# A change to a kernel

A Trainium2 kernel in raw Bass. Each change is traced through the code before it is run; then its result is given, and at the end why.

## The inputs

From the reference program:

~~~python
kernel_name = 'mk_perceiver_d2_seqx_r4_526a19'
~~~

The reference program's inputs, by name, type and shape:

~~~text
x: float32 [16, 64, 256]
ctx_1024: float32 [16, 256, 256]
fside_BxSxS2_0: float32 [16, 64, 256]
mask_BxSxS2_ik1: int32 [16, 64, 256]
L0_xattn_wq_k: float32 [256, 256]
L0_xattn_wq_b: float32 [256]
L0_xattn_wk_k: float32 [256, 256]
L0_xattn_wk_b: float32 [256]
L0_xattn_wv_k: float32 [256, 256]
L0_xattn_wv_b: float32 [256]
L0_xattn_wo_k: float32 [256, 256]
L0_xattn_wo_b: float32 [256]
L0_attn_Wq: float32 [256, 256]
L0_attn_bq: float32 [256]
L0_attn_Wk: float32 [256, 256]
L0_attn_bk: float32 [256]
L0_attn_Wv: float32 [256, 256]
L0_attn_bv: float32 [256]
L0_attn_Wr: float32 [256, 512]
L0_attn_br: float32 [512]
L0_attn_Wo: float32 [256, 256]
L0_attn_bo: float32 [256]
L0_ffn_gate_w: float32 [8, 256]
L0_ffn_gate_b: float32 [8]
L0_ffn_expert_w: float32 [8, 256, 256]
L0_ffn_expert_b: float32 [8, 256]
L1_xattn_W_q: float32 [256, 256]
L1_xattn_b_q: float32 [256]
L1_xattn_W_k: float32 [256, 256]
L1_xattn_b_k: float32 [256]
L1_xattn_W_v: float32 [256, 256]
L1_xattn_b_v: float32 [256]
L1_xattn_W_o: float32 [256, 256]
L1_xattn_b_o: float32 [256]
L1_attn_a_params: float32 [128]
L1_attn_B_w: float32 [256, 256]
L1_attn_C_w: float32 [256, 256]
L1_attn_D: float32 [256]
L1_ffn_norm1_w: float32 [256]
L1_ffn_Wq: float32 [256, 256]
L1_ffn_Wk: float32 [256, 64]
L1_ffn_Wv: float32 [256, 64]
L1_ffn_Wo: float32 [256, 256]
L1_ffn_norm2_w: float32 [256]
L1_ffn_router_w: float32 [256, 8]
L1_ffn_router_b: float32 [8]
L1_ffn_W1: float32 [8, 256, 1024]
L1_ffn_b1: float32 [8, 1024]
L1_ffn_W2: float32 [8, 256, 1024]
L1_ffn_b2: float32 [8, 1024]
L1_ffn_W3: float32 [8, 1024, 256]
L1_ffn_b3: float32 [8, 256]
~~~

## The kernel

This version passes the check below. Parts that the changes do not touch are left out, as marked.

~~~python
from contextlib import ExitStack
import numpy as np
import concourse.bass as bass
from concourse import mybir
F32 = mybir.dt.float32
F16 = mybir.dt.float16
I32 = mybir.dt.int32
U32 = mybir.dt.uint32
ALU = mybir.AluOpType
ACT = mybir.ActivationFunctionType
AX = mybir.AxisListType
P = 128
SEQS, SEQ, D = 16, 64, 256
KEYS = 256
TOKENS = SEQS * SEQ
TILES = TOKENS // P
DC = D // P
HEADS, DH = 16, 16
PAIRS = HEADS // 2
ROT = 32
EXPERTS = 8
FF = 1024
# ... lines 23 to 25 left out
PIECE = 512
PIECES = DC * 2 * FF // PIECE + FT * D // PIECE
# ... lines 28 to 41 stand in the diff
    "ffn": {"gate_w": 16, "gate_b": 8, "we": 4096, "be": 16},
    "xa1": {"wq": 512, "wk": 512, "wv": 512, "wo": 512, "bq": 2, "bk": 2, "bv": D, "bo": D},
# ... lines 44 to 50 stand in the diff
    def __init__(self, sem, base):
        self.sem, self.base = sem, base
def hold(eng, signal, n):
    if isinstance(n, int) and n <= 0:
        return
    eng.wait_ge(signal.sem, n + (signal.base + CREDIT))
# ... lines 57 to 71 left out
        self.eng, self.sem, self.n = eng, sem, 0
    def link(self, ins):
        ins.then_inc(self.sem, 1)
        self.n += 1
        self.eng.wait_ge(self.sem, self.n)
    def mark(self, ins):
        ins.then_inc(self.sem, 1)
        self.n += 1
    def join(self):
        self.eng.wait_ge(self.sem, self.n)
    def restart(self):
        if self.n:
            self.join()
            self.eng.sem_clear(self.sem)
            self.n = 0
def build(nc, t):
    ctx = ExitStack()
    with ctx:
        def sb(name, cols, dt=F32):
            return ctx.enter_context(nc.sbuf_tensor(name, [P, cols], dt))
        def sem(name):
            return ctx.enter_context(nc.semaphore(name))
        W = {}
        arena = sb("arena", RING * PIECES * PIECE)
        taken = 0
        for pack, fields in PACKS.items():
# ... lines 98 to 110 left out
        ident = W["const"]["ident"]
# ... lines 112 to 115 left out
        xn = sb("xn", D)
# ... lines 117 to 121 left out
        half = sb("half", 3)
        junk = sb("junk", D)
        probs = sb("probs", 2 * PAIRS * KEYS)
        pt = sb("pt", 2 * PAIRS * 2 * P)
        ctx_t = sb("ctx_t", 2 * DC * KEYS)
# ... lines 127 to 130 left out
        kbuf = sb("kbuf", 4 * 1024, F16)
        vbuf = sb("vbuf", 4 * 512, F16)
        qbuf = sb("qbuf", 4 * 2048, F16)
# ... lines 134 to 139 left out
        k32, q32 = kbuf[:, :].bitcast(F32), qbuf[:, :].bitcast(F32)[:, 0:512]
        v32, pt32 = vbuf[:, :].bitcast(F32), pt
        spare = qbuf[:, :].bitcast(F32)
# ... lines 143 to 156 left out
        xs = sb("xs", 2 * DC * P)
# ... lines 158 to 166 left out
        blocks, keys, turns = q32, k32[:, 0:256], k32[:, 512:1024]
# ... lines 168 to 172 left out
        hot = sb("hot", TILES * EXPERTS)
        hot2 = sb("hot2", TILES * EXPERTS)
# ... lines 175 to 177 left out
        ones = sb("ones", P)
        half_ident = sb("half_ident", P, F16)
        two = sb("two", 1)
        wb = sb("wb", DC * D)
        cg = sb("cg", DC * D)
# ... lines 183 to 190 left out
        rot2 = sb("rot2", 2 * D)
        vsum = rot
        comb = sb("comb", TILES * EXPERTS)
        combT = gateT
        wgt = sb("wgt", TILES * 4)
        ring = [arena[:, i * PIECES * PIECE:(i + 1) * PIECES * PIECE].bitcast(F16).rearrange("p (j n) -> p j n", j=PIECES)
                for i in range(RING)]
# ... lines 198 to 216 stand in the diff
        AB = ps[:, 2048:3072]
# ... lines 218 to 224 stand in the diff
            out = {}
# ... lines 226 to 242 left out
        G = {
            "ln": signals(rows_turned),
            "xa0": signals({**cross_counts, "weighted": 2 * SEQS, **each(8 * SEQS, "masked powered"), "negated": SEQS}),
            "sa": signals({**inner_counts, **each(TILES, "r_projected r_taken biased")}),
            "ffn": signals({**rows_turned, **each(TILES, "projected resid"), "expert": 16 * CHUNKS,
                            "relued": 16 * CHUNKS, "added": 14 * CHUNKS}),
# ... lines 249 to 269 left out
        routed, placed, ranked, scattered = sem("routed"), sem("placed"), sem("ranked"), sem("scattered")
        weights_in = [sem(f"weights_in{s}") for s in range(RING)]
        weights_ready, biases_in = sem("weights_ready"), sem("biases_in")
        rows_in = [sem(f"rows_in{s}") for s in range(AHEAD)]
        rows_turned_, x_taken, hidden_done, silued, gated_done = (
# ... lines 275 to 290 stand in the diff
        def value_slot(st, i):
            return tile(v32, i % 4) if st == "la" else v32[:, (i % 2) * 512:(i % 2) * 512 + D]
# ... lines 293 to 296 left out
        XA1_PIECES = 2 * INNER_STEPS + 2 * (TILES + 1)
# ... lines 298 to 304 stand in the diff
                sp.sem_inc(counter, CREDIT)
# ... lines 306 to 308 left out
            for name in ("const", "xa0"):
                sp.dma_start(W[name]["whole"], t[name]).then_inc(loaded[name][0], 16)
            def load_context(st, b):
                hold(sp, G[st]["c_split"], b - 1)
                sp.sem_inc(sp_passed, 1)
                src = t["ctx"][bass.ds(b, 1), :, :].rearrange("b p n -> (b p) n")
                sp.dma_start(contexts[b % 2], src).then_inc(ctx_loaded[b % 2], 16)
            def load_gp_turned(b):
                hold(sp, G["xa0"]["pt_dve"], 2 * b - 2)
                sp.sem_inc(sp_passed, 1)
                src = t["gp_turned"][bass.ds(b, 1), :, :].rearrange("b p n -> (b p) n")
# ... lines 320 to 345 left out
            for name in ("xa1", "la", "moe"):
                sp.dma_start(W[name]["whole"], t[name]).then_inc(loaded[name][0], 16)
# ... lines 348 to 359 left out
            for b in range(2):
# ... lines 361 to 367 stand in the diff
                pass_piece(c)
            for k in range(XA1_STEPS):
                if k == 0:
                    load_context("xa1", 2)
                if k + 3 < SEQS:
# ... lines 373 to 378 stand in the diff
                sp.dma_start(ring[e % RING], w_parts[e * PIECES:(e + 1) * PIECES, :, :].rearrange("j p n -> p j n"))\
                  .then_inc(weights_in[e % RING], 16)
            for s in range(2):
                sp.wait_ge(piece_stored[s], 16 * EXPERTS * PIECES // 2)
# ... lines 383 to 393 stand in the diff
                hold(sp, G["blocks"]["summed"], before)
                sp.sem_inc(sp_passed, 1)
# ... lines 396 to 405 stand in the diff
            def turn_rows(g, h):
# ... lines 407 to 426 left out
                last.then_inc(g["projected"].sem, 1)
# ... lines 428 to 555 left out
                    last.then_inc(g["projected"].sem, 1)
# ... lines 557 to 685 left out
                    last.then_inc(g["projected"].sem, 1)
# ... lines 687 to 791 left out
                    last.then_inc(g["projected"].sem, 1)
# ... lines 793 to 833 left out
                    last.then_inc(g["summed"].sem, 1)
# ... lines 835 to 845 left out
                    last.then_inc(g["projected"].sem, 1)
# ... lines 847 to 863 left out
                        turn_rope(k - 4)
# ... lines 865 to 889 stand in the diff
                if b >= 1:
                    pe.wait_ge(x_taken, b)
# ... lines 892 to 897 stand in the diff
                at = pe.value_load(place_of[0:1, b:b + 1], min_val=0, max_val=(RING - 1) * 2 * PIECES * PIECE)
                return e, weight_cols[:, bass.ds(at, 2 * PIECES * PIECE)]
            def hidden(b, e, weights):
                pe.wait_ge(chosen_, b + 1)
                if b >= 1:
                    pe.wait_ge(silued, 2 * b)
# ... lines 904 to 910 stand in the diff
                for j in range(4):
                    bank = S[:, j * 512:(j + 1) * 512]
                    for k in range(DC):
                        hi, lo = (block_x[:, b % 2, (2 * part + k) * P:(2 * part + k + 1) * P] for part in range(2))
                        o = (k * 4 + j) * 2 * PIECE
                        w_hi, w_lo = weights[:, o:o + PIECE], weights[:, o + PIECE:o + 2 * PIECE]
# ... lines 917 to 919 left out
                    if j % 2 == 1:
                        last.then_inc(hidden_done, 1)
            def turn_hidden(b):
                for hf in range(2):
                    pe.wait_ge(gated_done, 2 * b + hf + 1)
# ... lines 925 to 955 stand in the diff
                    down(b - 2, held[b - 2][1])
        @block.scalar
        def _(act):
# ... lines 959 to 963 left out
            def copy_turned(g, h):
                hold(act, g["turned"], h + 1)
                act.activation(XT[:, :, bass.ts(h, P)], C[:, 0:256].rearrange("p (c n) -> p c n", c=DC), ACT.Copy)\
                   .then_inc(g["xt"].sem, 1)
# ... lines 968 to 1040 left out
            def inner(st, scale):
# ... lines 1042 to 1059 left out
                def copy_rows(i):
                    hold(act, g["turned"], i + 1)
# ... lines 1062 to 1068 stand in the diff
                    hold(act, g["rstd"], i)
# ... lines 1070 to 1140 left out
            if "la" in RUN:
                inner("la", LA_SCALE)
# ... lines 1143 to 1171 stand in the diff
                    for hf in range(2):
                        if b >= 1:
# ... lines 1174 to 1179 stand in the diff
                        if b >= 3:
                            hold(act, G["blocks"]["summed"], b - 2)
                        r = slice(hf * 512, (hf + 1) * 512)
                        act.activation(hid[:, (b - 1) % 2, 0, r], AB[:, r], ACT.Copy).then_inc(hid_hi, 1)
# ... lines 1184 to 1186 left out
        def _(pool):
            chain = Chain(pool, pool_chain)
            for i, value in enumerate((-0.5, LN_EPS, RMS_EPS)):
                pool.memset(half[:, i:i + 1], value).then_inc(made, 1)
            pool.memset(ones[:, :], 1.0).then_inc(made, 1)
            pool.wait_ge(made, 4)
# ... lines 1193 to 1198 stand in the diff
                pool.tensor_tensor(out, temp, half[:, 0:1], ALU.pow).then_inc(g[signal].sem, 1)
# ... lines 1200 to 1242 left out
                    pool.tensor_tensor(lo, contexts[b % 2], hi, ALU.subtract).then_inc(g["c_split"].sem, 1)
# ... lines 1244 to 1294 left out
            def inner(st):
                g, w, prev = G[st], W[st], G[PREV[st]]
                pool.wait_ge(*loaded[st])
                for k in range(INNER_STEPS):
# ... lines 1299 to 1301 left out
                    if live(k, 3, TILES):
                        if st == "sa":
                            root_of_variance(g, k - 3)
                        else:
                            inverse_root(g, k - 3, 2, mv[:, 0:1], "squared", "rstd", rstd2[:, (k - 3) % 2:(k - 3) % 2 + 1])
                            pool.tensor_tensor(tile(x, k - 3), tile(x, k - 3), tile(xn_all, k - 3), ALU.add)\
                                .then_inc(g["summed_up"].sem, 1)
# ... lines 1309 to 1315 stand in the diff
                    else:
# ... lines 1317 to 1323 left out
            if "sa" in RUN:
                inner("sa")
                pool.wait_ge(*loaded["xa1"])
# ... lines 1327 to 1416 left out
            pool.wait_ge(cleared, 16)
            pool.wait_ge(routed, 3)
# ... lines 1419 to 1432 stand in the diff
            K = W["const"]
# ... lines 1434 to 1442 left out
            def add_output(g, h, src):
# ... lines 1444 to 1446 left out
                dve.tensor_tensor(tile(x, h), src, tile(x, h), ALU.add).then_inc(g["resid"].sem, 1)
# ... lines 1448 to 1641 left out
                        chain.mark(dve.tensor_scalar(part, both[b][:, :, 0, :], K["par_x"][:, 0:1], None, ALU.mult))
# ... lines 1643 to 1694 left out
            def by_tile(v):
                return v.rearrange("p (t e) -> p t e", e=8)
            def tiles_of(row):
                return row.unsqueeze(1).broadcast_to([P, TILES, 8])
# ... lines 1699 to 1718 left out
                    chain.mark(dve.tensor_tensor(by_tile(dst[:, :]), tiles_of(K["iota"][:, 0:8]),
                                                 by_tile(topf[:, :])[:, :, rank:rank + 1].broadcast_to([P, TILES, 8]),
                                                 ALU.is_equal))
# ... lines 1722 to 1743 left out
                    dve.tensor_tensor(total, total, relu[:, a % 4, :], ALU.add).then_inc(g["added"].sem, 1)
# ... lines 1745 to 1770 left out
            if "ssm" in RUN:
# ... lines 1772 to 1789 left out
                for k in range(TILES + 3):
                    if live(k, 3, TILES):
                        i = k - 3
                        hold(dve, g["rstd"], i + 1)
                        dve.tensor_scalar(tile(xn_all, i), tile(x, i), mv_pair[:, 2 * (i % 4):2 * (i % 4) + 1],
                                          rstd_pair[:, i % 4:i % 4 + 1], ALU.subtract, ALU.mult).then_inc(g["normed"].sem, 1)
# ... lines 1796 to 1806 left out
                    if live(k, 2, TILES):
                        i = k - 2
                        add_output(g, i, S[:, 1024 + (i % 2) * 512:1024 + (i % 2) * 512 + D])
# ... lines 1810 to 1815 stand in the diff
            dve.wait_ge(*loaded["moe"])
            dve.wait_ge(prep_mm, 6)
            chain.link(dve.tensor_tensor(by_tile(logit[:, :]), by_tile(S[:, 768:832]), tiles_of(w["router_b"]), ALU.add))
# ... lines 1819 to 1827 left out
            tops, found = by_tile(top[:, :]), by_tile(topf[:, :])
            for rank, dst in ((0, hot), (1, hot2)):
# ... lines 1830 to 1849 stand in the diff
            chain.link(dve.tensor_scalar(owners, owners, float(EXPERTS - 1), None, ALU.min))
# ... lines 1851 to 1853 left out
            chain.link(dve.tensor_scalar(sixth, owners, float(2 * RING), -RING * slot_cols, ALU.is_ge, ALU.mult))
# ... lines 1855 to 1904 stand in the diff
                        dve.wait_ge(silued, 2 * b + hf + 1)
# ... lines 1906 to 1914 stand in the diff
                        if b >= 3:
# ... lines 1916 to 1939 stand in the diff
    p = np.arange(P)
    c = {"ident": np.eye(P)}
    par = (p[:, None] // DH) % 2 == np.arange(2)[None, :]
    c["par_x"] = par
# ... lines 1944 to 1950 stand in the diff
    c["halves"] = (p % 32)[:, None] // EXPERTS == np.arange(2)[None, :]
# ... lines 1952 to 1954 left out
    half = D // 2
# ... lines 1956 to 1973 left out
def pack(name, parts):
    fields = PACKS[name]
    return np.ascontiguousarray(np.concatenate(
        [np.asarray(parts[f]).reshape(P, fields[f]).astype(np.float32, copy=False) for f in fields], axis=1))
def lay_out(v):
# ... lines 1979 to 1996 left out
    by_tile = lambda r: r.reshape(-1, 2, 4, 2, ROT).transpose(0, 1, 3, 2, 4).reshape(-1, 4 * P)
# ... lines 1998 to 2010 left out
    wk = f["Wk"].reshape(D, 4, DH)[:, groups].reshape(D, D)
# ... lines 2012 to 2024 stand in the diff
        .reshape(EXPERTS * PIECES, P, PIECE)
    return {n: np.ascontiguousarray(a) for n, a in out.items()}
def program(nc, arrays):
# ... lines 2028 to 2037 stand in the diff
    from concourse.bass_utils import run_bass_kernel_spmd as run
    nc = bacc.Bacc("TRN2", target_bir_lowering=False, num_devices=1)
# ... lines 2040 to 2044 stand in the diff
~~~

## The check

Each version is built for the chip and then run in the instruction-level simulator with its race detector on. The run must end, and the outputs must be finite and agree with the reference within bounds. A version can fail by a data race, a semaphore race, a deadlock, NaN or inf, wrong values, a read of memory that it has not written, or a refusal by the build. The simulator fills memory that was never written with NaN and refuses most reads of bytes that still belong to an earlier tile.

## Change 1, to the kernel above

~~~diff
--- before.py
+++ after.py
@@ -28,14 +28,16 @@
 BLOCK = 128
 BLOCKS = (2 * TOKENS + EXPERTS * (BLOCK - 1)) // BLOCK
 RING = 3
-AHEAD = 8
+AHEAD = 7
+FAST = 3
+ROW = D + 4
 LN_EPS, RMS_EPS = 1e-5, 1e-6
 CREDIT = 1
 BIG = 3.0e38
 INNER_STEPS = TILES + 4
 SA_SCALE, LA_SCALE = (DH + ROT) ** -0.5, DH ** -0.5
 PACKS = {
-    "const": {"ident": P, "par_x": 2, "par_s": 2, "par_o": 32, "iota": 24, "causal": SEQ, "tri": P, "cos": P, "sin": P,
+    "const": {"ident": P, "par_x": 2, "par_s": 2, "par_o": 32, "iota": P, "ids": TILES, "junk": 1, "causal": SEQ, "tri": P, "cos": P, "sin": P,
               "before": P, "steps": 8, "lane": 1, "halves": 2},
     "xa0": {"wq": 512, "wk": 512, "wv": 512, "wo": 512, "bq": 2, "bk": 2, "bv": D, "bo": D},
     "sa": {"wq": 512, "wk": 512, "wr": 1024, "wv": 512, "wo": 512, "bq": 4, "bk": 2, "br": 4, "bv": D, "bo": D},
@@ -44,7 +46,7 @@
     "ssm": {"bw": 512, "ct": 512, "a": 1, "d": DC},
     "four": {"fwd": 512, "inv": 512, "sines": P},
     "la": {"wq": 512, "wk": 512, "wv": 512, "wo": 512, "norm1": D, "norm2": D},
-    "moe": {"router_w": 16, "router_b": 8, "b3": D},
+    "moe": {"router_w": 16, "router_b": 8},
 }
 STAGED = ("xa0", "sa", "ffn", "xa1", "ssm", "four", "la")
 class Signal:
@@ -198,19 +200,29 @@
         weight_cols = arena[:, :].bitcast(F16)
         piece_in = sb("piece_in", 2 * PIECE)
         piece_out = sb("piece_out", 4 * PIECE, F16)
-        row_parts = [probs[:, o:o + 1024].bitcast(F16) for o in (1024, 3072)]
+        half_before, half_ones = sb("half_before", P, F16), sb("half_ones", P, F16)
+        row_regions = [probs[:, 1024:1804], probs[:, 3072:3852], pt[:, 3072:3852]]
+        def row_part(i):
+            at = i // 3 * ROW
+            return row_regions[i % 3][:, at:at + ROW]
         slots, owner = neg[:, 64:64 + 2 * TILES].bitcast(U32), neg[:, 0:24].bitcast(I32)
         place_of, ends_of = neg[:, 24:48].bitcast(I32), neg[:, 48:56].bitcast(I32)
-        block_rows = qbuf[:, 4096:4096 + AHEAD * 2 * D].rearrange("p (s n) -> p s n", s=AHEAD)
+        block_in = spare[:, 2048:2048 + AHEAD * ROW].rearrange("p (s n) -> p s n", s=AHEAD)
+        block_rows = qbuf[:, 4096:4096 + AHEAD * 2 * ROW].rearrange("p (s n) -> p s n", s=AHEAD)
+        row_tags = block_in[:, :, D:D + 4]
         block_x = qbuf[:, 2048:2048 + 2 * 512].rearrange("p (s n) -> p s n", s=2)
         gated = ctx_t
-        hidden_rows = probs[:, 0:2 * FF].rearrange("p (s n) -> p s n", s=2)
+        hidden_rows = [probs[:, o:o + FF] for o in (0, 2048)]
+        one_hot = [b[:, :].bitcast(F16).rearrange("p (t n) -> p t n", n=BLOCK) for b in (xs, rot2, wb)]
         hid = pt[:, :].bitcast(F16)[:, 0:4 * FF].rearrange("p (s a n) -> p s a n", s=2, a=2)
-        choice = vbuf[:, 1024:1024 + 2 * BLOCK].rearrange("p (s n) -> p s n", s=2)
-        bias_rows, bias_rest, biases = qbuf[:, 0:512], probs[:, 2048:2560], probs[:, 2560:3072]
+        choice = vbuf[:, 1024:1024 + 4 * BLOCK].rearrange("p (s n) -> p s n", s=4)
+        bias_rows, bias_rest, biases = cg[:, :].bitcast(F16)[:, 0:768], probs[:, 2048:2816], ctx_t[:, 0:768]
         block_out = vbuf[:, :].bitcast(F32)[:, 0:2 * D].rearrange("p (s n) -> p s n", s=2)
-        fetched = pt[:, :].rearrange("p (s n) -> p s n", n=D)
         route = kbuf[:, :].bitcast(F32)[:, 64:704]
+        tags = k32[:, 736:768].rearrange("p (t n) -> p t n", n=4)
+        row_weight, is_first, is_empty = k32[:, 768:772], k32[:, 772:773], k32[:, 773:774]
+        row_of = k32[:, 776:780].bitcast(U32)
+        near = [k32[:, 784 + i * 8:792 + i * 8] for i in range(5)]
         owners = route[:, 96:120]
         ps = ctx.enter_context(nc.psum_tensor("ps", [P, 8 * 512], F32))
         S = ps[:, 0:2048]
@@ -218,7 +230,7 @@
         M = ps[:, 3072:3584]
         C = ps[:, 3584:4096]
         sums = [ps[:, o:o + D] for o in (3072, 3584)]
-        turned_rows = M[:, 0:256].bitcast(F16)
+        turned_rows, gathered = M[:, 0:256].bitcast(F16), M
         block_sums = C[:, 0:D]
         shared = {}
         def signals(counts):
@@ -275,16 +287,14 @@
             sem(n) for n in ("block_turned", "block_x", "block_hidden", "block_silu", "block_gated"))
         biases_split, chosen_, h_turned, hid_hi, hid_lo, out_taken = (
             sem(n) for n in ("biases_split", "block_chosen", "block_h_turned", "block_hid_hi", "block_hid_lo", "block_taken"))
-        out_stored = [sem(f"out_stored{s}") for s in range(2)]
-        fetch_done = [sem(f"fetch_done{s}") for s in range(TILES)]
-        finished, cleared = sem("finished"), sem("cleared")
+        x_stored, prepared, added, hot_ready = (sem(n) for n in ("x_stored", "row_prepared", "rows_added", "hot_ready"))
+        cleared = sem("cleared")
         dve_chain, pool_chain = sem("dve_chain"), sem("pool_chain")
         dve_passed, pool_passed, act_passed, sp_passed = (sem(e + "_passed") for e in ("dve", "pool", "act", "sp"))
         made = sem("made")
         prep_mm, prep_dve, prep_act = sem("prep_mm"), sem("prep_dve"), sem("prep_act")
         tables, logits_taken = sem("tables"), sem("logits_taken")
         turn_tables, d_spread = sem("turn_tables"), sem("d_spread")
-        stored = sem("stored")
         block = ctx.enter_context(nc.Block())
         def tile(ap, h):
             return ap[:, bass.ts(h, D)]
@@ -298,7 +308,7 @@
         XA1_STEPS = SEQS + 1
         LA_PIECES = XA1_PIECES + 2 * XA1_STEPS
         LA_EXTRA = EXPERTS * PIECES - LA_PIECES - INNER_STEPS
-        w_parts, x_rows, y_rows = t["w_parts"], t["x_rows"], t["y_rows"]
+        w_parts, x_rows = t["w_parts"], t["x_rows"]
         @block.sync
         def _(sp):
             for counter, _ in shared.values():
@@ -361,7 +371,7 @@
                 load_context("xa1", b)
             sp.wait_ge(made, 6)
             sp.dma_start(x_rows.rearrange("(b p) n -> p b n", p=BLOCK),
-                         piece_out[:, 0:2 * D].unsqueeze(1).broadcast_to([BLOCK, BLOCKS, 2 * D])).then_inc(cleared, 16)
+                         piece_out[:, 0:2 * ROW].bitcast(F32).unsqueeze(1).broadcast_to([BLOCK, BLOCKS, ROW])).then_inc(cleared, 16)
             load_piece(0)
             load_piece(1)
             for c in range(XA1_PIECES):
@@ -373,6 +383,8 @@
                     load_context("xa1", k + 3)
                 pass_piece(XA1_PIECES + 2 * k)
                 pass_piece(XA1_PIECES + 2 * k + 1)
+            hold(sp, G["xa1"]["c_split"], SEQS)
+            sp.dma_start(biases, t["b12"]).then_inc(biases_in, 16)
             for c in range(LA_PIECES, EXPERTS * PIECES):
                 pass_piece(c)
             def load_expert(e):
@@ -383,11 +395,17 @@
             load_expert(0)
             load_expert(1)
             hold(sp, G["la"]["xt"], TILES)
-            sp.dma_start(biases, t["b12"]).then_inc(biases_in, 16)
             load_expert(2)
+            hold(sp, G["la"]["summed_up"], TILES)
+            sp.dma_start(t["out"][0:TOKENS, :].rearrange("(i p) n -> p i n", p=P),
+                         x[:, :].rearrange("p (i n) -> p i n", n=D)).then_inc(x_stored, 16)
+            sp.dma_start(t["out"][TOKENS:TOKENS + P, :], x[:, 0:D]).then_inc(x_stored, 16)
             for e in range(RING):
                 sp.wait_ge(weights_in[e], 16)
                 sp.sem_inc(weights_ready, 1)
+            sp.wait_ge(scattered, 16 * 2 * TILES)
+            for b in range(AHEAD):
+                sp.dma_start(block_in[:, b, :], x_rows[b * BLOCK:(b + 1) * BLOCK, :]).then_inc(rows_in[b], 16)
             sp.wait_ge(routed, 2)
             for e in range(RING, EXPERTS):
                 before = sp.value_load(ends_of[0:1, e - RING:e - RING + 1], min_val=0, max_val=BLOCKS)
@@ -396,10 +414,7 @@
                 load_expert(e)
                 sp.wait_ge(weights_in[e % RING], 16 * (e // RING + 1))
                 sp.sem_inc(weights_ready, 1)
-            for i in range(TILES):
-                sp.wait_ge(finished, i + 1)
-                sp.dma_start(t["out"][:, i * D:(i + 1) * D], x[:, i * D:(i + 1) * D]).then_inc(stored, 16)
-            sp.wait_ge(stored, 16 * TILES)
+            sp.wait_ge(added, 16 * BLOCKS)
         @block.tensor
         def _(pe):
             pe.wait_ge(*loaded["const"])
@@ -865,25 +880,15 @@
             if "la" in RUN:
                 inner("la")
             w = W["moe"]
+            pe.wait_ge(made, 8)
             pe.wait_ge(prep_dve, 6)
-            chosen = route[:, 0:64]
-            pe.matmul(S[:, 512:576], W["const"]["before"], chosen, start=True, stop=False)
+            chosen = kbuf[:, 128:192]
+            pe.matmul(S[:, 512:576], half_before[:, :], chosen, start=True, stop=False)
             for i in range(TILES - 1):
                 later = chosen[:, i * 8:(i + 1) * 8].unsqueeze(1).broadcast_to([P, TILES - 1 - i, 8])
-                pe.matmul(S[:, 512 + (i + 1) * 8:576].rearrange("p (t e) -> p t e", e=8), ones[:, :], later,
+                pe.matmul(S[:, 512 + (i + 1) * 8:576].rearrange("p (t e) -> p t e", e=8), half_ones[:, :], later,
                           start=False, stop=i == TILES - 2)
-            pe.matmul(S[:, 1024:1032], ones[:, :], route[:, 64:72], start=True, stop=True).then_inc(ranked, 1)
-            pe.wait_ge(prep_dve, 7)
-            for i in range(TILES):
-                last = pe.transpose(AB[0:8, i * P:(i + 1) * P], comb[:, i * 8:(i + 1) * 8], ident)
-            last.then_inc(prep_mm, 1)
-            pe.wait_ge(prep_dve, 8)
-            for i in range(TILES):
-                if i >= 2:
-                    pe.wait_ge(prep_dve, 8 + i - 1)
-                pe.matmul(sums[i % 2], combT[0:8, i * P:(i + 1) * P], w["b3"][0:8, :],
-                          start=True, stop=True).then_inc(prep_mm, 1)
-            pe.wait_ge(prep_dve, 8 + TILES)
+            pe.matmul(S[:, 1024:1088], half_ones[:, :], chosen, start=True, stop=True).then_inc(ranked, 1)
             ident16 = half_ident[:, :]
             def turn_block(b):
                 pe.wait_ge(rows_in[b % AHEAD], 16 * (b // AHEAD + 1))
@@ -892,6 +897,15 @@
                 for q in range(4):
                     last = pe.transpose(turned_rows[:, q * P:(q + 1) * P],
                                         block_rows[:, b % AHEAD, q * P:(q + 1) * P], ident16)
+                last.then_inc(rows_turned_, 1)
+            def gather(b):
+                pe.wait_ge(hot_ready, b + 1)
+                if b >= 1:
+                    pe.wait_ge(x_taken, b)
+                for q in range(4):
+                    for i in range(TILES):
+                        last = pe.matmul(gathered[:, q * P:(q + 1) * P], row_part(i).bitcast(F16)[:, q * P:(q + 1) * P],
+                                         one_hot[b][:, i, :], start=i == 0, stop=i == TILES - 1)
                 last.then_inc(rows_turned_, 1)
             def find_weights(b):
                 e = pe.value_load(owner[0:1, b:b + 1], min_val=0, max_val=EXPERTS - 1)
@@ -904,7 +918,7 @@
                     pe.wait_ge(gated_done, 2 * b)
                 for j in range(4):
                     r = slice(32 * j, 32 * j + 32)
-                    pe.matmul(S[:, j * 512:(j + 1) * 512], choice[r, b % 2, :], bias_rows[r, :],
+                    pe.matmul(S[:, j * 512:(j + 1) * 512], choice[r, b % 4, :], bias_rows[r, 0:512],
                               start=True, stop=False, skip_group_check=True)
                 pe.wait_ge(x_taken, b + 1)
                 pe.wait_ge(weights_ready, e + 1)
@@ -925,31 +939,36 @@
                     if b >= 1:
                         pe.wait_ge(hid_lo, 2 * b - 1 + hf)
                     for f in range(4 * hf, 4 * hf + 4):
-                        last = pe.transpose(AB[:, f * P:(f + 1) * P], hidden_rows[:, b % 2, f * P:(f + 1) * P], ident)
+                        last = pe.transpose(AB[:, f * P:(f + 1) * P], hidden_rows[b % 2][:, f * P:(f + 1) * P], ident)
                     last.then_inc(h_turned, 1)
             def down(b, weights):
                 pe.wait_ge(hid_lo, 2 * b + 2)
                 if b >= 1:
                     pe.wait_ge(out_taken, b)
+                pe.matmul(block_sums, choice[0:32, b % 4, :], bias_rows[0:32, 512:768], start=True, stop=False)
                 for f in range(FT):
                     hi, lo = (hid[:, b % 2, part, f * P:(f + 1) * P] for part in range(2))
                     o = (8 + f // 2) * 2 * PIECE + (f % 2) * D
                     w_hi, w_lo = weights[:, o:o + D], weights[:, o + PIECE:o + PIECE + D]
-                    pe.matmul(block_sums, hi, w_hi, start=f == 0, stop=False)
+                    pe.matmul(block_sums, hi, w_hi, start=False, stop=False)
                     pe.matmul(block_sums, lo, w_hi, start=False, stop=False)
                     last = pe.matmul(block_sums, hi, w_lo, start=False, stop=f == FT - 1)
                 last.then_inc(G["blocks"]["summed"].sem, 1)
-            pe.wait_ge(made, 5)
+            hold(pe, G["la"]["row_lo"], TILES)
+            gather(0)
             pe.wait_ge(routed, 2)
             pe.wait_ge(biases_split, 1)
-            turn_block(0)
             held = {}
             for b in range(BLOCKS + 2):
-                if b + 1 < BLOCKS:
+                if FAST < b + 1 < BLOCKS:
                     turn_block(b + 1)
                 if b < BLOCKS:
                     held[b] = find_weights(b)
                     hidden(b, *held[b])
+                if b + 1 < FAST:
+                    gather(b + 1)
+                if b + 1 == FAST:
+                    turn_block(b + 1)
                 if 1 <= b <= BLOCKS:
                     turn_hidden(b - 1)
                 if b >= 2:
@@ -1062,7 +1081,7 @@
                     act.activation(XT[:, :, i * P:(i + 1) * P], C[:, 256:512].rearrange("p (c n) -> p c n", c=DC),
                                    ACT.Copy).then_inc(g["xt"].sem, 1)
                 def take_high(i):
-                    act.activation(row_parts[i % 2][:, (i // 2) * 2 * D:(i // 2) * 2 * D + D], xn[:, :], ACT.Copy)\
+                    act.activation(row_part(i).bitcast(F16)[:, 0:D], xn[:, :], ACT.Copy)\
                        .then_inc(g["row_hi"].sem, 1)
                 def square(i):
                     hold(act, g["resid"], i + 1)
@@ -1143,29 +1162,25 @@
             act.wait_ge(routed, 1)
             act.activation(wgt[:, 8:16], wgt[:, 0:8], ACT.Exp).then_inc(prep_act, 1)
             def load_rows(b):
-                act.dma_start(block_rows[:, b % AHEAD, :], x_rows[b * BLOCK:(b + 1) * BLOCK, :])\
+                act.dma_start(block_in[:, b % AHEAD, :], x_rows[b * BLOCK:(b + 1) * BLOCK, :])\
                    .then_inc(rows_in[b % AHEAD], 16)
             def take_rows(b):
                 act.wait_ge(rows_turned_, b + 1)
                 if b >= 2:
                     act.wait_ge(hidden_done, 2 * b - 2)
-                act.activation(block_x[:, b % 2, :], turned_rows, ACT.Copy).then_inc(x_taken, 1)
+                act.activation(block_x[:, b % 2, :], gathered if b < FAST else turned_rows, ACT.Copy).then_inc(x_taken, 1)
+            def take_sums(b):
+                hold(act, G["blocks"]["summed"], b + 1)
+                act.wait_ge(prepared, 2 * b + 2)
+                if b >= 2:
+                    act.wait_ge(added, 16 * (b - 1))
+                act.activation(block_out[:, b % 2, :], block_sums, ACT.Copy, scale=row_weight[:, b % 4:b % 4 + 1])\
+                   .then_inc(out_taken, 1)
                 if b + AHEAD < BLOCKS:
                     load_rows(b + AHEAD)
-            def take_sums(b):
-                hold(act, G["blocks"]["summed"], b + 1)
-                if b >= 2:
-                    act.wait_ge(out_stored[b % 2], 16 * (b // 2))
-                act.activation(block_out[:, b % 2, :], block_sums, ACT.Copy).then_inc(out_taken, 1)
-                act.wait_ge(out_taken, b + 1)
-                act.dma_start(y_rows[b * BLOCK:(b + 1) * BLOCK, :], block_out[:, b % 2, :])\
-                   .then_inc(out_stored[b % 2], 16)
-            act.wait_ge(scattered, 16 * 2 * TILES)
-            for b in range(AHEAD):
-                load_rows(b)
             take_rows(0)
             for b in range(BLOCKS + 2):
-                if b + 1 < BLOCKS:
+                if FAST < b + 1 < BLOCKS:
                     take_rows(b + 1)
                 if b < BLOCKS:
                     act.wait_ge(hidden_done, 2 * b + 1)
@@ -1174,6 +1189,8 @@
                             act.wait_ge(gated_done, 2 * b - 1 + hf)
                         r = slice(hf * 512, (hf + 1) * 512)
                         act.activation(gated[:, r], S[:, r], ACT.Silu).then_inc(silued, 1)
+                if b + 1 <= FAST:
+                    take_rows(b + 1)
                 if 1 <= b <= BLOCKS:
                     for hf in range(2):
                         act.wait_ge(h_turned, 2 * b - 1 + hf)
@@ -1193,6 +1210,8 @@
             pool.wait_ge(*loaded["const"])
             pool.tensor_copy(half_ident[:, :], ident).then_inc(made, 1)
             pool.memset(piece_out[:, 0:2 * PIECE], 0.0).then_inc(made, 1)
+            pool.tensor_copy(half_before[:, :], W["const"]["before"]).then_inc(made, 1)
+            pool.tensor_copy(half_ones[:, :], ones[:, :]).then_inc(made, 1)
             def inverse_root(g, h, eps, source, waited, signal, out=rstd[:, :], temp=var[:, :]):
                 hold(pool, g[waited], h + 1)
                 chain.link(pool.tensor_tensor(temp, source, half[:, eps:eps + 1], ALU.add))
@@ -1309,7 +1328,7 @@
                     if live(k, 4, TILES) and st == "la":
                         i = k - 4
                         hold(pool, g["row_hi"], i + 1)
-                        own = row_parts[i % 2][:, (i // 2) * 2 * D:(i // 2 + 1) * 2 * D]
+                        own = row_part(i).bitcast(F16)[:, 0:2 * D]
                         pool.tensor_tensor(own[:, D:], xn[:, :], own[:, 0:D], ALU.subtract).then_inc(g["row_lo"].sem, 1)
                     if st == "sa":
                         pieces = range(2 * k, 2 * k + 2)
@@ -1419,14 +1438,14 @@
             for i in range(TILES):
                 for rank in range(2):
                     pool.indirect_dma_start(x_rows[:, :], bass.IndirectOffsetOnAxis(ap=slots[:, 2 * i + rank:2 * i + rank + 1], axis=0),
-                                            row_parts[i % 2][:, i // 2 * 2 * D:(i // 2 + 1) * 2 * D], None).then_inc(scattered, 16)
-            for s in range(2):
-                pool.wait_ge(out_stored[s], 16 * ((BLOCKS + 1 - s) // 2))
-            for i in range(TILES):
-                for rank in range(2):
-                    pool.indirect_dma_start(fetched[:, 2 * i + rank, :], None, y_rows[:, :],
-                                            bass.IndirectOffsetOnAxis(ap=slots[:, 2 * i + rank:2 * i + rank + 1], axis=0))\
-                        .then_inc(fetch_done[i], 16)
+                                            row_part(i), None).then_inc(scattered, 16)
+            pool.wait_ge(x_stored, 32)
+            for b in range(BLOCKS):
+                pool.wait_ge(out_taken, b + 1)
+                if b >= 1:
+                    pool.wait_ge(added, 16 * b)
+                pool.indirect_dma_start(t["out"][:, :], bass.IndirectOffsetOnAxis(ap=row_of[:, b % 4:b % 4 + 1], axis=0),
+                                        block_out[:, b % 2, :], None, compute_op=ALU.add).then_inc(added, 16)
         @block.vector
         def _(dve):
             chain = Chain(dve, dve_chain)
@@ -1810,6 +1829,14 @@
                         chain.link(dve.bn_stats(stat6[:, :], tile(x, i)))
                         dve.bn_aggr(mv_pair[:, 2 * (i % 4):2 * (i % 4) + 2], stat6[:, :]).then_inc(g["stats"].sem, 1)
                     chain.restart()
+            hold(dve, G["ssm"]["projected"], TILES)
+            dve.wait_ge(biases_in, 16)
+            chain.link(dve.tensor_copy(bias_rows, biases))
+            chain.link(dve.tensor_tensor(bias_rest, biases, bias_rows, ALU.subtract))
+            chain.link(dve.tensor_scalar(bias_rest, bias_rest, K["halves"][:, 1:2], None, ALU.mult))
+            dve.scalar_tensor_tensor(out=bias_rows, in0=bias_rows, scalar=K["halves"][:, 0:1], in1=bias_rest,
+                                     op0=ALU.mult, op1=ALU.add).then_inc(biases_split, 1)
+            dve.wait_ge(biases_split, 1)
             if "la" in RUN:
                 inner("la", LA_SCALE)
             w = W["moe"]
@@ -1830,20 +1857,44 @@
                 chain.mark(dve.tensor_tensor(by_tile(dst[:, :]), tiles_of(K["iota"][:, 0:8]),
                                              found[:, :, rank:rank + 1].broadcast_to([P, TILES, 8]), ALU.is_equal))
             chain.join()
-            chosen, per_tile = route[:, 0:64], route[:, 64:72]
-            chain.link(dve.tensor_tensor(chosen, hot[:, :], hot2[:, :], ALU.add))
-            dve.tensor_reduce(per_tile, chosen.rearrange("p (t e) -> p e t", e=8), AX.X, ALU.add).then_inc(prep_dve, 1)
+            chosen, total = kbuf[:, 128:192], route[:, 64:72]
+            dve.tensor_tensor(chosen, hot[:, :], hot2[:, :], ALU.add).then_inc(prep_dve, 1)
             dve.tensor_tensor(wgt[:, 0:8], tops[:, :, 1], tops[:, :, 0], ALU.subtract).then_inc(routed, 1)
             dve.wait_ge(ranked, 1)
             above, blocks_of, ends, starts = route[:, 128:192], route[:, 72:80], route[:, 80:88], route[:, 88:96]
-            chain.link(dve.tensor_tensor(by_tile(above), S[:, 1024:1032].unsqueeze(2).broadcast_to([P, 8, 8]),
+            chain.link(dve.tensor_reduce(total, S[:, 1024:1088].rearrange("p (t e) -> p e t", e=8), AX.X, ALU.add))
+            chain.link(dve.tensor_tensor(by_tile(above), total.unsqueeze(2).broadcast_to([P, 8, 8]),
                                          tiles_of(K["steps"]), ALU.is_gt))
             chain.link(dve.tensor_reduce(blocks_of, by_tile(above), AX.X, ALU.add))
             chain.link(dve.tensor_tensor_scan(ends, ones[:, 0:8], blocks_of, 0.0, ALU.mult, ALU.add))
             chain.mark(dve.tensor_tensor(starts, ends, blocks_of, ALU.subtract))
+            place = route[:, 384:448]
+            chain.join()
+            chain.link(dve.scalar_tensor_tensor(out=by_tile(place), in0=tiles_of(starts), scalar=float(BLOCK),
+                                                in1=by_tile(S[:, 512:576]), op0=ALU.mult, op1=ALU.add))
+            spots = route[:, 576:592].rearrange("p (t r) -> p t r", r=2)
+            for rank, src in ((0, hot), (1, hot2)):
+                picked = route[:, 448 + rank * 64:512 + rank * 64]
+                chain.link(dve.tensor_tensor(picked, place, src[:, :], ALU.mult))
+                chain.mark(dve.tensor_reduce(spots[:, :, rank], by_tile(picked), AX.X, ALU.add))
+            chain.join()
+            def spread_spots(b):
+                apart, first_at, second_at, mine, at = near
+                chain.mark(dve.tensor_scalar(first_at, spots[:, :, 0], float(-BLOCK * b), None, ALU.add))
+                chain.mark(dve.tensor_scalar(second_at, spots[:, :, 1], float(-BLOCK * b), None, ALU.add))
+                chain.link(dve.tensor_tensor(apart, spots[:, :, 0], spots[:, :, 1], ALU.subtract))
+                chain.link(dve.scalar_tensor_tensor(out=mine, in0=first_at, scalar=float(BLOCK), in1=apart,
+                                                    op0=ALU.is_lt, op1=ALU.mult))
+                if b >= 1:
+                    chain.link(dve.scalar_tensor_tensor(out=mine, in0=first_at, scalar=0.0, in1=mine,
+                                                        op0=ALU.is_ge, op1=ALU.mult))
+                chain.link(dve.tensor_tensor(at, mine, second_at, ALU.add))
+                dve.tensor_tensor(one_hot[b], K["iota"].unsqueeze(1).broadcast_to([P, TILES, BLOCK]),
+                                  at.unsqueeze(2).broadcast_to([P, TILES, BLOCK]), ALU.is_equal).then_inc(hot_ready, 1)
+            spread_spots(0)
             past = route[:, 192:384]
             chain.link(dve.tensor_tensor(by_tile(past), ends.unsqueeze(1).broadcast_to([P, 24, 8]),
-                                         K["iota"].unsqueeze(2).broadcast_to([P, 24, 8]), ALU.is_le))
+                                         K["iota"][:, 0:24].unsqueeze(2).broadcast_to([P, 24, 8]), ALU.is_le))
             chain.link(dve.tensor_reduce(route[:, 96:120], by_tile(past), AX.X, ALU.add))
             third, sixth = route[:, 592:616], route[:, 616:640]
             slot_cols = float(2 * PIECES * PIECE)
@@ -1855,50 +1906,45 @@
             chain.link(dve.tensor_tensor(third, third, sixth, ALU.add))
             dve.scalar_tensor_tensor(out=place_of[:, :], in0=owners, scalar=slot_cols, in1=third,
                                      op0=ALU.mult, op1=ALU.add).then_inc(routed, 1)
-            dve.wait_ge(routed, 2)
-            place = route[:, 384:448]
-            chain.link(dve.scalar_tensor_tensor(out=by_tile(place), in0=tiles_of(starts), scalar=float(BLOCK),
-                                                in1=by_tile(S[:, 512:576]), op0=ALU.mult, op1=ALU.add))
-            spots = route[:, 576:592].rearrange("p (t r) -> p t r", r=2)
-            for rank, src in ((0, hot), (1, hot2)):
-                picked = route[:, 448 + rank * 64:512 + rank * 64]
-                chain.link(dve.tensor_tensor(picked, place, src[:, :], ALU.mult))
-                chain.mark(dve.tensor_reduce(spots[:, :, rank], by_tile(picked), AX.X, ALU.add))
+            def choose_biases(b):
+                if b >= 4:
+                    hold(dve, G["blocks"]["summed"], b - 3)
+                dve.tensor_scalar(choice[:, b % 4, :], owners[:, b:b + 1].broadcast_to([P, P]), K["lane"], None,
+                                  ALU.is_equal).then_inc(chosen_, 1)
+            choose_biases(0)
+            dve.wait_ge(prep_act, 2)
+            chain.mark(dve.tensor_copy(tags[:, :, 0], K["ids"]))
+            chain.mark(dve.tensor_copy(tags[:, :, 1], found[:, :, 0]))
+            chain.link(dve.tensor_scalar(wgt[:, 16:24], wgt[:, 8:16], 1.0, None, ALU.add))
+            chain.link(dve.reciprocal(wgt[:, 24:32], wgt[:, 16:24]))
+            chain.link(dve.tensor_tensor(tags[:, :, 3], wgt[:, 8:16], wgt[:, 24:32], ALU.mult))
+            chain.link(dve.tensor_tensor(tags[:, :, 2], wgt[:, 24:32], tags[:, :, 3], ALU.subtract))
+            for r, region in enumerate(row_regions):
+                own = (TILES + 2 - r) // 3
+                chain.mark(dve.tensor_copy(region.rearrange("p (t n) -> p t n", n=ROW)[:, 0:own, D:D + 4],
+                                           tags[:, r::3, :]))
             chain.join()
             dve.tensor_copy(slots[:, :], route[:, 576:592]).then_inc(routed, 1)
-            dve.wait_ge(prep_act, 2)
-            chain.link(dve.tensor_scalar(wgt[:, 16:24], wgt[:, 8:16], 1.0, None, ALU.add))
-            chain.link(dve.reciprocal(wgt[:, 24:32], wgt[:, 16:24]))
-            chain.link(dve.tensor_tensor(wgt[:, 16:24], wgt[:, 8:16], wgt[:, 24:32], ALU.mult))
-            for dst, wi in ((hot, 24), (hot2, 16)):
-                chain.mark(dve.tensor_tensor(by_tile(dst[:, :]), by_tile(dst[:, :]),
-                                             wgt[:, wi:wi + 8].unsqueeze(2).broadcast_to([P, 8, 8]), ALU.mult))
-            chain.join()
-            dve.tensor_tensor(comb[:, :], hot[:, :], hot2[:, :], ALU.add).then_inc(prep_dve, 1)
-            dve.wait_ge(prep_mm, 7)
-            dve.tensor_copy(combT[0:8, :], AB[0:8, 0:TOKENS]).then_inc(prep_dve, 1)
-            hold(dve, G["la"]["summed_up"], TILES)
-            for i in range(TILES):
-                dve.wait_ge(prep_mm, 8 + i)
-                dve.tensor_tensor(tile(x, i), sums[i % 2], tile(x, i), ALU.add).then_inc(prep_dve, 1)
-            dve.wait_ge(prep_dve, 8 + TILES)
             chain.restart()
-            dve.wait_ge(scattered, 16 * 2 * TILES)
-            dve.wait_ge(biases_in, 16)
-            chain.link(dve.tensor_copy(bias_rows, biases))
-            chain.link(dve.tensor_tensor(bias_rest, biases, bias_rows, ALU.subtract))
-            chain.link(dve.tensor_scalar(bias_rest, bias_rest, K["halves"][:, 1:2], None, ALU.mult))
-            dve.scalar_tensor_tensor(out=bias_rows, in0=bias_rows, scalar=K["halves"][:, 0:1], in1=bias_rest,
-                                     op0=ALU.mult, op1=ALU.add).then_inc(biases_split, 1)
-            def choose_biases(b):
-                if b >= 2:
-                    dve.wait_ge(hidden_done, 2 * b - 2)
-                dve.tensor_scalar(choice[:, b % 2, :], owners[:, b:b + 1].broadcast_to([P, P]), K["lane"], None,
-                                  ALU.is_equal).then_inc(chosen_, 1)
-            choose_biases(0)
-            for b in range(BLOCKS + 1):
+            def prepare(b):
+                dve.wait_ge(rows_in[b % AHEAD], 16 * (b // AHEAD + 1))
+                if b >= 4:
+                    dve.wait_ge(out_taken, b - 3)
+                    dve.wait_ge(added, 16 * (b - 3))
+                tag, s = row_tags[:, b % AHEAD, :], b % 4
+                chain.mark(dve.tensor_tensor(is_first, tag[:, 1:2], owners[:, b:b + 1], ALU.is_equal))
+                chain.link(dve.tensor_scalar(is_empty, tag[:, 0:1], 0.0, K["junk"], ALU.is_equal, ALU.mult))
+                dve.tensor_scalar(row_weight[:, s:s + 1], tag[:, 2:3], is_first, tag[:, 3:4], ALU.mult, ALU.add)\
+                   .then_inc(prepared, 1)
+                dve.scalar_tensor_tensor(out=row_of[:, s:s + 1], in0=is_empty, scalar=-1.0, in1=tag[:, 0:1],
+                                         op0=ALU.add, op1=ALU.add).then_inc(prepared, 1)
+                dve.wait_ge(prepared, 2 * b + 2)
+                chain.restart()
+            for b in range(BLOCKS + 2):
                 if b + 1 < BLOCKS:
                     choose_biases(b + 1)
+                if b + 1 < FAST:
+                    spread_spots(b + 1)
                 if b < BLOCKS:
                     dve.wait_ge(hidden_done, 2 * b + 2)
                     for hf in range(2):
@@ -1906,9 +1952,9 @@
                         if b >= 2:
                             dve.wait_ge(h_turned, 2 * b - 3 + hf)
                         r = slice(hf * 512, (hf + 1) * 512)
-                        dve.tensor_tensor(hidden_rows[:, b % 2, r], S[:, 1024 + hf * 512:1024 + (hf + 1) * 512], gated[:, r],
+                        dve.tensor_tensor(hidden_rows[b % 2][:, r], S[:, 1024 + hf * 512:1024 + (hf + 1) * 512], gated[:, r],
                                           ALU.mult).then_inc(gated_done, 1)
-                if b >= 1:
+                if 1 <= b <= BLOCKS:
                     for hf in range(2):
                         r = slice(hf * 512, (hf + 1) * 512)
                         dve.wait_ge(hid_hi, 2 * b - 1 + hf)
@@ -1916,24 +1962,14 @@
                             hold(dve, G["blocks"]["summed"], b - 2)
                         dve.tensor_tensor(hid[:, (b - 1) % 2, 1, r], AB[:, r], hid[:, (b - 1) % 2, 0, r],
                                           ALU.subtract).then_inc(hid_lo, 1)
-            weights = wgt[:, 16:32].rearrange("p (r t) -> p r t", r=2)
-            for i in range(TILES):
-                dve.wait_ge(fetch_done[i], 32)
-                xt = tile(x, i)
-                chain.link(dve.scalar_tensor_tensor(out=xt, in0=fetched[:, 2 * i, :], scalar=weights[:, 1, i:i + 1],
-                                                    in1=xt, op0=ALU.mult, op1=ALU.add))
-                dve.scalar_tensor_tensor(out=xt, in0=fetched[:, 2 * i + 1, :], scalar=weights[:, 0, i:i + 1],
-                                         in1=xt, op0=ALU.mult, op1=ALU.add).then_inc(finished, 1)
+                if b >= 2:
+                    prepare(b - 2)
 def channels_first(w):
     return w.reshape(DC, P, -1).transpose(1, 0, 2)
 def column(b):
     return b.reshape(DC, P).T
 def rows(b):
     return np.broadcast_to(b, (P, b.shape[-1]))
-def padded(a):
-    out = np.zeros((P, a.shape[1]), a.dtype)
-    out[:a.shape[0]] = a
-    return out
 def by_parity(wo):
     return wo.reshape(PAIRS, 2, DH, D).transpose(0, 2, 1, 3).reshape(P, 2, D)
 def constants():
@@ -1944,7 +1980,9 @@
     c["par_o"] = p[:, None] // SEQ == np.arange(2 * DH)[None, :] // DH
     rot_par = ((p[:, None] - 2 * DH) // ROT) % 2 == np.arange(2)[None, :]
     c["par_s"] = np.where(p[:, None] < 2 * DH, par, rot_par)
-    c["iota"] = np.tile(np.arange(24), (P, 1))
+    c["iota"] = np.tile(np.arange(P), (P, 1))
+    c["ids"] = np.arange(TILES)[None, :] * P + p[:, None] + 1
+    c["junk"] = (TOKENS + 1 + p)[:, None]
     c["steps"] = np.tile(BLOCK * np.arange(8), (P, 1))
     c["before"] = p[:, None] < p[None, :]
     c["lane"] = np.where(p % 32 < 2 * EXPERTS, p % EXPERTS, -1)[:, None]
@@ -2012,13 +2050,13 @@
     wv = f["Wv"].reshape(D, 4, DH)[:, groups].reshape(D, D)
     out["la"] = pack("la", {"wq": channels_first(f["Wq"]), "wk": channels_first(wk), "wv": channels_first(wv),
                             "wo": channels_first(f["Wo"]), "norm1": rows(f["norm1_w"]), "norm2": rows(f["norm2_w"])})
-    biases = np.zeros((4, 32, 512), np.float32)
+    biases = np.zeros((4, 32, 768), np.float32)
     for half in range(2):
-        biases[:, half * EXPERTS:(half + 1) * EXPERTS] = \
+        biases[:, half * EXPERTS:(half + 1) * EXPERTS, 512:] = f["b3"]
+        biases[:, half * EXPERTS:(half + 1) * EXPERTS, 0:512] = \
             np.concatenate([f["b1"], f["b2"]], axis=1).reshape(EXPERTS, 4, 512).transpose(1, 0, 2)
-    out["b12"] = biases.reshape(P, 512)
-    out["moe"] = pack("moe", {"router_w": channels_first(f["router_w"]), "router_b": rows(f["router_b"]),
-                              "b3": padded(f["b3"])})
+    out["b12"] = biases.reshape(P, 768)
+    out["moe"] = pack("moe", {"router_w": channels_first(f["router_w"]), "router_b": rows(f["router_b"])})
     both = np.concatenate([f["W1"], f["W2"]], axis=2).reshape(EXPERTS, DC, P, 4, PIECE).transpose(0, 1, 3, 2, 4)
     w3 = f["W3"].reshape(EXPERTS, FT // 2, 2, P, D).transpose(0, 1, 3, 2, 4)
     out["w"] = np.concatenate([both.reshape(EXPERTS, 8, P, PIECE), w3.reshape(EXPERTS, 4, P, PIECE)], axis=1)\
@@ -2028,10 +2066,9 @@
     t = {}
     for name, a in arrays.items():
         t[name] = nc.dram_tensor(f"in_{name}", a.shape, mybir.dt.from_np(a.dtype), kind="ExternalInput").ap()
-    t["out"] = nc.dram_tensor("out_x", (P, TILES * D), F32, kind="ExternalOutput").ap()
+    t["out"] = nc.dram_tensor("out_x", (TOKENS + P, D), F32, kind="ExternalOutput").ap()
     t["w_parts"] = nc.dram_tensor("w_parts", (EXPERTS * PIECES, P, 2 * PIECE), F16).ap()
-    t["x_rows"] = nc.dram_tensor("x_rows", (BLOCKS * BLOCK, 2 * D), F16).ap()
-    t["y_rows"] = nc.dram_tensor("y_rows", (BLOCKS * BLOCK, D), F32).ap()
+    t["x_rows"] = nc.dram_tensor("x_rows", (BLOCKS * BLOCK, ROW), F32).ap()
     build(nc, t)
 def kernel(**inputs):
     import concourse.bacc as bacc
@@ -2040,5 +2077,4 @@
     arrays = lay_out({n: np.asarray(a) for n, a in inputs.items()})
     program(nc, arrays)
     r = run(nc, [{f"in_{n}": a for n, a in arrays.items()}], core_ids=[0])
-    return np.ascontiguousarray(
-        r.results[0]["out_x"].reshape(P, TILES, D).transpose(1, 0, 2).reshape(SEQS, SEQ, D))
+    return np.ascontiguousarray(r.results[0]["out_x"][:TOKENS].reshape(SEQS, SEQ, D))
~~~

### Trace

1. Hunks in order.
- Constants: `AHEAD` 8 to 7, `FAST` 3, `ROW` 260; const pack gains wide `iota`, `ids`, `junk`; moe loses `b3`.
- Views: `row_regions` (probs, pt), `block_in`/`block_rows`/`row_tags` (qbuf), `one_hot` (xs, rot2, wb), `choice` four slots, biases to `cg`/`ctx_t`, small fields in k32, `gathered` = M.
- Semaphores: `x_stored`, `prepared`, `added`, `hot_ready` in; `out_stored`, `fetch_done`, `finished`, `stored` out.
- sync: wider clearing, early biases load, x stored to `out`, first row loads, final wait on `added`.
- tensor: f16 ranking, `gather` for blocks 0 to 2, b3 through `down`.
- scalar: scaled `take_sums`, refill of rows moved there.
- pool: `made` 7 and 8; scatter of 260-word rows; accumulating scatter into `out`.
- vector: bias split before la, spots, one-hots, tags, `prepare`.
- host: biases 768 wide, output `TOKENS + P` rows.

2. Sizes. `row_regions` hold 780 = 3·260 words. Tiles 0,3,6 / 1,4,7 / 2,5 give `own` = 10//3, 9//3, 8//3 = 3, 3, 2, which matches `tags[:, r::3, :]`. `block_in` spans f32 columns 2048 to 3868 of 4096; `block_rows` starts at f16 column 4096 with stride 520, the same bytes. A one-hot is 512 f32 = 1024 f16 = 8·128. `choice` is f16 1024 to 1536 of vbuf, above `block_out` (f16 0 to 1024). `hidden_rows` at probs 0 and 2048 end at 1024 and 3072, where the row regions begin. `hid` ends at pt column 2048. New SBUF is 512 bytes plus 452 for constants, less 1024 for `b3`. No overlap among these.

3. Clearing. Does the source have zeros for 260 words? `piece_out[:, 0:2 * ROW]` is 520 f16, inside the memset of 1024. `made` 6 still counts the memset, because the two new copies follow it on pool. The f16 copies raise the count to 8, and `pe.wait_ge(made, 8)` precedes their first read. BLOCKS is (2048+1016)//128 = 23, and all 23·128 rows are zeroed before `pool.wait_ge(cleared, 16)`.

4. Early biases. `hold(sp, G["xa1"]["c_split"], SEQS)` precedes the load into `ctx_t`. The reader waits `biases_in` 16 and `G["ssm"]["projected"]` TILES before writing `cg` and probs 2048 to 2816. The next writer of `ctx_t` printed is the Silu of block 0, behind `hidden_done`, behind `pe.wait_ge(biases_split, 1)`. Uses of `ctx_t`, `cg` and pt columns 3072 to 3852 inside ssm, four and la are left out, so nothing is concluded there. Can DVE starve? The load follows only xa1 pieces and pool's splits, which do not need DVE's la part.

5. Ranking. `chosen` is f16 with 0/1 values, exact. `kbuf[:, 128:192]` is k32 64 to 96, below `total` at route 64. The sixth `prep_dve` increment moved to the add that writes it, so `pe.wait_ge(prep_dve, 6)` covers it. Column totals arrive per tile at S 1024 to 1088 and are reduced over t. DVE now reads S 512 to 576 for `place` before `choose_biases(0)`. The PE write that could overlap is `hidden(0)`, which waits `chosen_` 1, so the reads are finished.

6. One-hots, b = 0, 1, 2. If rank-0's spot is in block b, `mine` = spot0−spot1, so `at` = spot0−128b; otherwise `at` = spot1−128b. Experts differ between ranks, so both never fall in one block. For b = 0 the missing `>= 0` test is vacuous. Every intermediate is behind `chain.link`. Is `at` rewritten too soon? Between `spread_spots(0)` and (1) stand several linked DVE instructions, so the earlier reader is finished. `iota` now has 128 columns; the printed uses slice to 8 or 24, or use all.

7. `gather`. Stationary is 128 tokens by 128 row columns, moving is [tokens, 128 slots], giving [columns, slots], the layout transposing gave. Each q finishes its eight matmuls before the next starts; a `first_mm` clears bits, not finished data, as the Trainium skill's PSUM page says. The four quarters fill 512 fp32 columns, exactly one bank. `hold(pe, G["la"]["row_lo"], TILES)` orders the row bytes; DVE's tag writes touch only words 256 to 259, which gather does not read.

8. Rhythm. Iteration 0: PE hidden(0) (x_taken 1), gather(1) (hot_ready 2, x_taken 1), while ACT does Silu(0), then take_rows(1). Iteration 2: hidden(2), then turn_block(3); ACT take_rows(3) follows Silu(2). Iteration 3: turn_block(4) precedes hidden(3), and ACT take_rows(4) needs `hidden_done` 6, already reached by hidden(2). Last: b = 22 issues no further turn. Is there a cycle with `take_sums(0)` at iteration 2? It waits `prepared` 2, given by DVE at the end of its iteration 2, whose inputs (`hid_hi`) ACT issued earlier in the same iteration. No cycle. `prepare(0)` needs rows_in[0], hence `scattered`, hence `routed` 3, which DVE issues before its loop.

9. Row slots. Block 7 reuses slot 0: ACT loads it in `take_sums(0)` after `summed` 1 and `prepared` 2. PE's reads, where there are any, precede `summed`; the tag reads precede `prepared`. DVE waits 32 on rows_in[0] for block 7. The ACT load reading x_rows is ordered after scatter through sync's `scattered` wait, rows_in and `prepared`.

10. Four-slot buffers. `choose_biases(b)` waits `summed` b−3, so `down(b-4)` has read its slot. `row_weight` waits `out_taken` b−3; `row_of` waits `added` 16(b−3). `is_first` and `is_empty` are single, but `dve.wait_ge(prepared, 2 * b + 2)` finishes their readers before the next block. `chain.restart()` joins before clearing, and DVE alone waits on that semaphore.

11. Tags. Could a row get the other rank's weight? tag2 = w1−w2 and tag3 = w2; if the first expert owns the block, the weight is w1, otherwise w2. An empty row has all tags 0, so weight 0, and index (junk−1) = TOKENS+p. A real row has id−1 = i·128+p, the order of `"(i p) n -> p i n"`. The last legal index is TOKENS+127, the last row of `out`.

12. Accumulate. The Trainium skill's DMA page warns that a repeated index, or two accumulates in flight, loses additions. Within a block, tokens are unique and junk rows differ by p. Between blocks, `pool.wait_ge(added, 16 * b)` serialises, which also makes the shared count unambiguous. The base is covered by `x_stored` 32, the full total of both stores, behind `summed_up` TILES. `block_out` slot b%2 is refilled after `added` 16(b−1), when block b−2 has landed. Accumulate is issued from GpSimd, as that page requires.

13. `down` with b3. `choice[0:32]` has lanes 0 to 15 matching high and low halves; `bias_rows[0:32, 512:768]` carries b3 in both. It starts the group, and the other matmuls no longer start it. Dropped waits: the old `made` 5 is subsumed by 8, and the old x additions of b3 have gone with `prep_mm` 7 onwards. Sync ends with `added` 16·23.

14. Weighing. No fault appears in the printed lines. The riskiest new access is the read-modify-write of `out`; the `added` wait before each scatter closes it. What remains open is residency of pt, cg and ctx_t in unprinted stages. The forecast is a pass.

Verdict before the run: it passes the check (chance of passing: 77 in 100).

### Result

The version passed the check. It also gave the right result on a Trainium2 chip.

## Why change 1 passed

A near version produced NaN or inf:

~~~text
NonfiniteError: probs has 12 nan elements, 0.018028846153846156%
~~~

From that version to this one (the hunks that bear on the fault; 5 others are left out):

~~~diff
--- before.py
+++ after.py
@@ -31,5 +31,5 @@
 AHEAD = 7
 FAST = 3
-ROW = 2 * D + 8
+ROW = D + 4
 LN_EPS, RMS_EPS = 1e-5, 1e-6
 CREDIT = 1
@@ -204,10 +204,11 @@
         row_regions = [probs[:, 1024:1804], probs[:, 3072:3852], pt[:, 3072:3852]]
         def row_part(i):
-            at = i // 3 * (ROW // 2)
-            return row_regions[i % 3][:, at:at + ROW // 2].bitcast(F16)
+            at = i // 3 * ROW
+            return row_regions[i % 3][:, at:at + ROW]
         slots, owner = neg[:, 64:64 + 2 * TILES].bitcast(U32), neg[:, 0:24].bitcast(I32)
         place_of, ends_of = neg[:, 24:48].bitcast(I32), neg[:, 48:56].bitcast(I32)
-        block_rows = qbuf[:, 4096:4096 + AHEAD * ROW].rearrange("p (s n) -> p s n", s=AHEAD)
-        row_tags = spare[:, 2048:2048 + AHEAD * ROW // 2].rearrange("p (s n) -> p s n", s=AHEAD)[:, :, D:D + 4]
+        block_in = spare[:, 2048:2048 + AHEAD * ROW].rearrange("p (s n) -> p s n", s=AHEAD)
+        block_rows = qbuf[:, 4096:4096 + AHEAD * 2 * ROW].rearrange("p (s n) -> p s n", s=AHEAD)
+        row_tags = block_in[:, :, D:D + 4]
         block_x = qbuf[:, 2048:2048 + 2 * 512].rearrange("p (s n) -> p s n", s=2)
         gated = ctx_t
@@ -405,5 +406,5 @@
             sp.wait_ge(scattered, 16 * 2 * TILES)
             for b in range(AHEAD):
-                sp.dma_start(block_rows[:, b, :], x_rows[b * BLOCK:(b + 1) * BLOCK, :]).then_inc(rows_in[b], 16)
+                sp.dma_start(block_in[:, b, :], x_rows[b * BLOCK:(b + 1) * BLOCK, :]).then_inc(rows_in[b], 16)
             sp.wait_ge(routed, 2)
             for e in range(RING, EXPERTS):
@@ -1162,5 +1163,5 @@
             act.activation(wgt[:, 8:16], wgt[:, 0:8], ACT.Exp).then_inc(prep_act, 1)
             def load_rows(b):
-                act.dma_start(block_rows[:, b % AHEAD, :], x_rows[b * BLOCK:(b + 1) * BLOCK, :])\
+                act.dma_start(block_in[:, b % AHEAD, :], x_rows[b * BLOCK:(b + 1) * BLOCK, :])\
                    .then_inc(rows_in[b % AHEAD], 16)
             def take_rows(b):
@@ -2068,5 +2069,5 @@
     t["out"] = nc.dram_tensor("out_x", (TOKENS + P, D), F32, kind="ExternalOutput").ap()
     t["w_parts"] = nc.dram_tensor("w_parts", (EXPERTS * PIECES, P, 2 * PIECE), F16).ap()
-    t["x_rows"] = nc.dram_tensor("x_rows", (BLOCKS * BLOCK, ROW), F16).ap()
+    t["x_rows"] = nc.dram_tensor("x_rows", (BLOCKS * BLOCK, ROW), F32).ap()
     build(nc, t)
 def kernel(**inputs):
~~~

The place most easily broken is the 260-word row: 512 fp16 values followed by four fp32 tag words. `row_part(i)` now gives an F32 view, and `x_rows` and `block_in` are F32, so the tags cross every row DMA as fp32. Compute still reads the values as fp16, through `.bitcast(F16)` or the F16 view `block_rows`, and stops at column 512.

In the near version `row_part(i)` was F16 and 520 wide. The message counts 12 NaN as 0.018028846153846156%, hence 66560 elements, which is 128 × 520: one whole row part in `probs`. Gather takes only 128-column slices, so the likely reader is the indirect scatter. A weight's low fp32 half may be any 16-bit pattern, including an fp16 NaN.

The reverse view is safe. An fp32 word with all exponent bits set would need all five exponent bits set in its upper fp16, and finite fp16 values never have that.

The deciding rule, that an operand is tested for finiteness in the dtype of the view through which it is read, comes from the message together with the code. Source and destination were both F16, and the DMA page reserves a cast for differing dtypes, so the near version would likely move the same bytes on a chip; not run.

The trace in hindsight. The forecast was right.

Steps 9 to 12 close the new row, tag and accumulate paths, and step 12 rightly rests on the `added` wait. The risk shown by the near version was missed: step 2 matches `block_in` and `block_rows` as the same bytes, and step 11 follows the tag values, but neither asks in which dtype the DMAs read the mixed row.

Step 4 left the use of `ctx_t`, `cg` and `pt` in unprinted stages open. The pass settles it for the simulator, and the chip run gave a right result. Step 8 relies on the place of the `take_sums` call, which is not printed.

To carry over. When fp32 words are packed beside fp16 data in one buffer, check the dtype under which each whole-row DMA reads it: finite fp16 pairs stay finite seen as fp32, but halves of an fp32 word can be fp16 NaN.
